# A change to a kernel

A Trainium2 kernel in raw Bass. Each change is traced through the code before it is run; then its result is given, and at the end why.

## The inputs

From the reference program:

~~~python
kernel_name = 'mk_macaron_d1_jaxref_r4_5dcc6d'
~~~

The reference program's inputs, by name, type and shape:

~~~text
L0_attn_x: float32 [2, 2048, 256]
L0_attn_Wq: float32 [256, 256]
L0_attn_bq: float32 [256]
L0_attn_Wk: float32 [256, 256]
L0_attn_bk: float32 [256]
L0_attn_Wv: float32 [256, 256]
L0_attn_bv: float32 [256]
L0_attn_Wo: float32 [256, 256]
L0_attn_bo: float32 [256]
L0_ffn_router_w: float32 [4, 256]
L0_ffn_rn_g: float32 [256]
L0_ffn_rn_b: float32 [256]
L0_ffn_w1: float32 [4, 256, 512]
L0_ffn_ln_g: float32 [4, 512]
L0_ffn_ln_b: float32 [4, 512]
L0_ffn_w2: float32 [4, 512, 256]
L0_ffn_on_g: float32 [256]
L0_ffn_on_b: float32 [256]
~~~

## The kernel

This version passes the check below. Parts that the changes do not touch are left out, as marked.

~~~python
from contextlib import ExitStack
import concourse.bass as bass
from concourse import mybir
ALU = mybir.AluOpType
ACT = mybir.ActivationFunctionType
AX = mybir.AxisListType
F32 = mybir.dt.float32
F16 = mybir.dt.float16
U32 = mybir.dt.uint32
I32 = mybir.dt.int32
RMAX = bass.bass_isa.ReduceOp.max
P = 128
EPS = 1e-5
EPS_GATE = 1e-8
EXPONENT = 0x7F800000
TINY = 2.0 ** -40
# ... lines 17 to 20 left out
def macaron_kernel(nc, x, Wq, bq, Wk, bk, Wv, bv, Wo, bo, router_w, rn_g, rn_b, w1, ln_g, ln_b, w2, on_g, on_b, out):
    NB, T, D = x.shape
    E, _, H = w1.shape
    NT = NB * T // P
    KC = D // P
    HC = H // P
# ... lines 27 to 33 left out
    GT = 16
    GQ = GT // TB
    TO = 8
# ... lines 37 to 45 left out
    slots_in = [nc.dram_tensor(f"slots_in{b}", (E * REG, 2 * D), F16).ap() for b in range(2)]
    w2_kept = nc.dram_tensor("w2_kept", (P, 2 * HC * E * D), F16).ap()
    slots_out = [nc.dram_tensor(f"slots_out{b}", (NJ * S2, D), F32).ap() for b in range(2)]
    with ExitStack() as ctx:
        def sb(name, shape, dt=F32):
            return ctx.enter_context(nc.sbuf_tensor(name, shape, dt))
# ... lines 52 to 54 left out
        bank = [banks[:, i] for i in range(8)]
        X = sb("X", [P, NT, D])
        w1h, w1l = ([[sb(f"w1{part}{c}{m}", [P, E, P], F16) for m in range(HC)] for c in range(KC)] for part in "hl")
        w2all = sb("w2all", [P, 2, HC, E, D], F16)
        w2h, w2l = ([w2all[:, part, k] for k in range(HC)] for part in range(2))
        gramh, graml = ([sb(f"gram{part}{c}", [P, E, D], F16) for c in range(KC)] for part in "hl")
        routw = sb("routw", [P, KC, 2 * E], F16)
        routc = sb("routc", [P, E])
        ong = sb("ong", [P, D])
        onb = sb("onb", [P, D])
        identf = sb("identf", [P, P])
        ident16 = sb("ident16", [P, P], F16)
        upper16 = sb("upper16", [P, P], F16)
        ones16 = sb("ones16", [P, P], F16)
        consts = sb("consts", [P, 4, TB])
        half_, inv_d, eps_, mone = (consts[:, k] for k in range(4))
        nhalf = sb("nhalf", [P, TB])
        before = sb("before", [P, E, E])
        after = sb("after", [P, E, E])
        jrow = sb("jrow", [P, NJ])
        area = sb("area", [P, 101 * 256])
        def at_kb(kb, shape, dt=F32):
            n = 1
            for k in shape:
                n *= k
            words = n if dt == F32 else n // 2
            assert 256 * kb + words <= 101 * 256
            v = area[:, int(256 * kb):int(256 * kb) + words]
            v = v if dt == F32 else v.bitcast(dt)
            names = "abcdef"[:len(shape)]
            if len(shape) == 1:
                return v
            return v.rearrange(f"p ({' '.join(names)}) -> p {' '.join(names)}", **dict(zip(names, shape)))
        gamB = at_kb(0, [E, H])
        w1T = at_kb(8, [2, HC, D])
        w2r = at_kb(16, [E, HC, D])
# ... lines 91 to 93 left out
        Rh = at_kb(0, [2, HC, S2], F16)
        Rl = at_kb(4, [2, HC, S2], F16)
        ysb = at_kb(8, [R_Y, D])
# ... lines 97 to 104 stand in the diff
        hs = at_kb(95, [R_HS, 2, 2, D], F16)
        rnbB = at_kb(84, [KC, P])
        ones = at_kb(80, [P])
# ... lines 108 to 115 left out
        hTa2 = at_kb(94, [2, 2 * KC, P], F16)
# ... lines 117 to 120 left out
        shl = at_kb(8, [2, 2, KC, HPC, CH], F16)
        zst = at_kb(16, [2, 2, KC, P])
        ktok = at_kb(24, [2, 2, TB, D], F16)
        vtok = at_kb(32, [2, 2, TB, D], F16)
        qx = at_kb(40, [2, HPC, KC, 2, P], F16)
# ... lines 126 to 128 left out
        qp = at_kb(68, [KC, 2, BT], F16)
        kp = at_kb(72, [2, KC, 2, BT], F16)
# ... lines 131 to 137 left out
        gamx = sb("gamx", [P, E * HC])
        betx = sb("betx", [P, E * HC])
# ... lines 140 to 145 left out
        mxa = sb("mxa", [P, 4, 4])
        ones4 = sb("ones4", [4, P])
        sumgb = sb("sumgb", [P, 1])
        big = sb("big", [P, 6])
        capn = sb("capn", [P, 6])
        q = sb("q", [P, 6])
        qi = sb("qi", [P, 6])
        sc = sb("sc", [P, 8])
        epsq, bscale, kappa, aev, iys, gscale = (sc[:, k:k + 1] for k in (0, 1, 2, 4, 5, 7))
        qc, q1, qr, q2, qa, sa = (q[:, k:k + 1] for k in range(6))
        wTh = sb("wTh", [P, 3, KC, D], F16)
        wTl = sb("wTl", [P, 3, KC, D], F16)
# ... lines 158 to 163 left out
        xst = sb("xst", [P, GQ, TB, 6])
        xmv = sb("xmv", [P, GQ, TB, 2])
        xve = sb("xve", [P, GQ, TB])
        xrs = sb("xrs", [P, GQ, TB])
        xnr = sb("xnr", [P, GQ, TB])
        r2t = sb("r2t", [P, GQ, TB])
# ... lines 170 to 177 left out
        m01 = sb("m01", [P, TO, E], F16)
# ... lines 179 to 184 left out
        spos = sb("spos", [P, 2, 2, TO], U32)
        padf = sb("padf", [P, E])
        padp = sb("padp", [P, 2, E], I32)
        zrow = sb("zrow", [P, 2 * D], F16)
# ... lines 189 to 204 left out
        pos = sb("pos", [P, 2, 2, GT], U32)
# ... lines 206 to 212 left out
        s12 = sb("s12", [P, 2, 2, 2], F16)
# ... lines 214 to 220 left out
        hTh = sb("hTh", [P, KC, BT], F16)
        hTl = sb("hTl", [P, KC, BT], F16)
# ... lines 223 to 225 left out
        l_w128, l_w2, l_gam, l_bet, l_betr, l_rw, l_on = (sem(n) for n in (
            "l_w128", "l_w2", "l_gam", "l_bet", "l_betr", "l_rw", "l_on"))
        l_hT = [sem(f"l_slots_T{r}") for r in range(R_HT)]
        l_hs = [sem(f"l_slots{r}") for r in range(R_HS)]
        st_y = [sem(f"stored_slots{r}") for r in range(R_Y)]
        g_y = [sem(f"gathered{r}") for r in range(R_C)]
        sc_h = [sem(f"scattered{k}") for k in range(GO)]
        sc_p = [sem(f"pads_written{b}") for b in range(2)]
        s_out = sem("stored")
        (p_id, p_k, p_m, p_ws, p_c, p_mx, p_mt, p_md, p_mb, p_q, p_gam, p_w1g, p_w1h, p_w1l, p_w2h, p_w2l, p_wt, p_wtc,
         p_g, p_gh, p_gl, p_rt, p_rc, p_rw, p_on) = (sem("p_" + n) for n in (
            "identity", "constants", "m", "less_row", "centred", "maxima", "maxima_T", "maxima_diag", "maxima_all", "q",
            "gam", "w1g", "w1h", "w1l", "w2h", "w2l", "wt", "wtc", "g", "gh", "gl", "rt", "rc", "rw", "on"))
        (r_mv, r_rs, r_nr, r_v2, r_r2, r_hh, r_hl, r_T, r_hT, r_L, r_lgd, r_ex, r_m, r_pre, r_cnt, r_sp, r_pad, r_tab,
         r_pos, r_gate) = (sem("r_" + n) for n in (
            "stats", "rstd", "norm_ready", "var_again", "rstd_again", "rows_high", "rows_low", "rows_T_psum", "rows_T",
            "logits_psum", "logits_less_max", "exp", "chosen", "prefix_psum", "prefix_copied", "slots_found",
            "pads_found", "tables", "positions", "gates"))
        r_xb = [sem(f"r_x_with_bias{b}") for b in range(2)]
        (b_h2, b_U, b_var, b_ve, b_sd, b_s12, b_sdT, b_sdr, b_A, b_Rh, b_Rl, b_O, b_Y) = (
            sem("b_" + n) for n in (
                "h2", "gram_psum", "var", "var_guarded", "stds", "std_parts", "std_T_psum",
# ... lines 248 to 260 left out
        g_y3 = [sem(f"gathered_last{k}") for k in range(GQ)]
# ... lines 262 to 266 left out
        def wait(eng, s, value):
            if value > 0:
                eng.wait_ge(s, value)
# ... lines 270 to 283 left out
        OFFSET_AT = 14
# ... lines 285 to 302 left out
        def turned(i):
            return i if i < 2 * GT else max(2 * GT, i - GT)
# ... lines 305 to 311 stand in the diff
            return bank[7] if O % 2 == 0 else bank[6]
        def token_bank(i):
# ... lines 314 to 330 left out
        def quad_in(c):
            return 2 * GQ + (c - 4) // TB if c % TB == 0 and 0 <= (c - 4) // TB < GQ else None
        @block.sync
        def _(sp):
            def load_x(k):
                sp.dma_start(X[:, k * TB:(k + 1) * TB, :], x_t[:, k * TB:(k + 1) * TB, :]).then_inc(l_x[k], 16)
            for k in range(GQ):
# ... lines 338 to 341 left out
            for e in range(0, E, 2):
                sp.dma_start(w2r[:, e:e + 2], w2[e:e + 2].rearrange("e (c p) n -> p e c n", p=P)).then_inc(l_w2, 16)
            sp.wait_ge(p_ws, E)
            sp.dma_start(betR[:, :, :].rearrange("p e n -> p (e n)"),
                         ln_b.rearrange("(a e) n -> a (e n)", a=1)).then_inc(l_betr, 16)
            for d, v in ((ong, on_g), (onb, on_b)):
                sp.dma_start(d[:, :], v.rearrange("(a n) -> a n", a=1).to_broadcast([P, D])).then_inc(l_on, 16)
            for k in range(GQ, NBLK):
# ... lines 350 to 352 left out
                             allow_slow_non_contiguous=True).then_inc(l_att, 16)
            for d, v in ((bvB, bv), (boB, bo)):
                sp.dma_start(d[:, :], v.rearrange("(a n) -> a n", a=1).to_broadcast([P, D])).then_inc(l_att, 16)
            def pads(G):
                sp.wait_ge(r_pad, G + 1)
                if G >= 2:
                    sp.wait_ge(b_h2, NJ * (G - 1))
                    sp.wait_ge(b_U, NJ * (G - 1))
                for e in range(E):
                    row = sp.value_load(padp[0:1, G % 2, e:e + 1], min_val=0, max_val=(E - 1) * REG + GT * P)
# ... lines 363 to 389 left out
            def mixture(f):
# ... lines 391 to 394 left out
                if f == 0:
# ... lines 396 to 402 left out
                    sp.wait_ge(p_w2h, HC)
                    sp.wait_ge(p_w2l, HC)
# ... lines 405 to 445 left out
        def _(pool):
# ... lines 447 to 454 left out
            pool.memset(mx[:, :, :], 0.0).then_inc(p_id, 1)
# ... lines 456 to 472 left out
            pool.iota(jrow[:, :], pattern=[[1, NJ]], base=0, channel_multiplier=0,
                      allow_small_or_imprecise_dtypes=True).then_inc(p_k, 1)
# ... lines 475 to 484 left out
            def quad_rstd(Q):
                pool.wait_ge(r_mv, Q + 1)
                pool.tensor_tensor(xrs[:, Q % GQ], xve[:, Q % GQ], nhalf[:, :], ALU.pow).then_inc(r_rs, 1)
            def quad_again(Q):
                pool.wait_ge(r_v2, Q + 1)
                cols = slice(Q % GQ * TB, (Q % GQ + 1) * TB)
                pool.tensor_tensor(r2[:, cols], r2t[:, Q % GQ], nhalf[:, :], ALU.pow).then_inc(r_r2, 1)
# ... lines 492 to 524 left out
            def route(G):
                Q0 = GQ * G
# ... lines 527 to 530 left out
                for Q in range(Q0 + 2, Q0 + GQ):
                    quad_rstd(Q)
                for Q in range(Q0 + 2, Q0 + GQ):
                    quad_again(Q)
# ... lines 535 to 544 stand in the diff
                if f == 0:
                    route(G)
                quad_rstd(GQ * (G + 1))
                pair_std(p0)
                pair_std(p0 + 1)
                for p in range(p0, p0 + NP):
                    g, j = group(p)
                    if g == G and j % 2 == 0 and j // 2 < GQ:
                        quad_again(GQ * (G + 1) + j // 2)
# ... lines 554 to 561 left out
                    if g == G and j % 2 == 1 and j // 2 + 1 < GQ:
                        quad_rstd(GQ * (G + 1) + j // 2 + 1)
# ... lines 564 to 574 left out
                if f == 1:
# ... lines 576 to 579 left out
                    last_rstd(GQ - 1)
# ... lines 581 to 593 left out
            def clear():
                pool.wait_ge(p_w1l, KC * HC)
                pool.wait_ge(r_L, 2 * GT)
                pool.memset(qx.rearrange("p b a c d t -> p (b a c d t)").bitcast(F32), 0.0).then_inc(a_zero, 1)
            def rs(n):
# ... lines 599 to 603 left out
                pool.tensor_tensor(f[:, 1], me, mo, ALU.subtract)
# ... lines 605 to 619 left out
            def key_low(n):
                wait(pool, a_kh, n + 1)
                pool.tensor_tensor(kp[:, n % 2, :, 1], kf, kp[:, n % 2, :, 0], ALU.subtract).then_inc(a_kl, 1)
            def score_low(c, m):
                wait(pool, a_sh, KC * c + (m + 1))
                wait(pool, a_y, c - 1)
                pool.tensor_tensor(shl[:, c % 2, 1, m], sm[:, m], shl[:, c % 2, 0, m], ALU.subtract).then_inc(a_sl, 1)
# ... lines 627 to 658 left out
        def _(dve):
            step = Steps(dve, dve_done)
            def quad_norm(Q):
                b, k = Q % GQ, Q % NBLK
                if Q < NBLK:
                    dve.wait_ge(l_x[k], 16)
                else:
                    dve.wait_ge(a_x, TB * (k + 1))
                wait(dve, r_hh, TB * (Q - GQ + 1))
                for t in range(TB):
                    last = dve.bn_stats(xst[:, b, t, :], X[:, k * TB + t, :])
                step(last)
                for t in range(TB):
                    last = dve.bn_aggr(xmv[:, b, t, :], xst[:, b, t, :])
                step(last)
                dve.tensor_scalar(xve[:, b], xmv[:, b, :, 1], EPS, None, ALU.add).then_inc(r_mv, 1)
            def quad_factors(Q):
                b = Q % GQ
                dve.wait_ge(r_rs, Q + 1)
                wait(dve, r_r2, Q - GQ + 1)
# ... lines 679 to 683 left out
            def row_low(i):
                dve.wait_ge(r_hh, i + 1)
                dve.tensor_tensor(rows_of(i)[:, 1], h_of(i), rows_of(i)[:, 0], ALU.subtract).then_inc(r_hl, 1)
            def logits(O):
                ts = slice(O % GO * TO, (O % GO + 1) * TO)
                dve.wait_ge(r_L, TO * (O + 1))
                dve.wait_ge(r_r2, 2 * O + 2)
                step(dve.scalar_tensor_tensor(out=lga[:, :, :],
                                              in0=logit_bank(O)[:, 0:TO * E].rearrange("p (t e) -> p t e", e=E),
                                              scalar=qi[:, 2:3], in1=r2[:, ts].unsqueeze(2).to_broadcast([P, TO, E]),
                                              op0=ALU.mult, op1=ALU.mult))
                step(dve.tensor_tensor(lgc[:, :, :], lga[:, :, :], routc[:, :].unsqueeze(1).to_broadcast([P, TO, E]),
                                       ALU.add))
                step(dve.tensor_reduce(lmax[:, :], lgc[:, :, :], AX.X, ALU.max))
                dve.tensor_tensor(lgd[:, :, :], lgc[:, :, :], lmax[:, :].unsqueeze(2).to_broadcast([P, TO, E]),
                                  ALU.subtract).then_inc(r_lgd, 1)
            def choose(O):
                ts = slice(O % GO * TO, (O % GO + 1) * TO)
                dve.wait_ge(r_ex, O + 1)
                other = ex[:, ts].unsqueeze(2).to_broadcast([P, TO, E, E])
                own = ex[:, ts].unsqueeze(3).to_broadcast([P, TO, E, E])
                dve.tensor_tensor(gt[:, :, :, :], other, own, ALU.is_gt)
                step(dve.tensor_tensor(ge[:, :, :, :], other, own, ALU.is_ge))
                for m, mask in ((gt, after), (ge, before)):
                    last = dve.tensor_tensor(m[:, :, :, :], m[:, :, :, :],
                                             mask[:, :, :].unsqueeze(1).to_broadcast([P, TO, E, E]), ALU.mult)
                step(last)
                step(dve.tensor_tensor(gt[:, :, :, :], gt[:, :, :, :], ge[:, :, :, :], ALU.add))
                step(dve.tensor_reduce(rank[:, ts], gt[:, :, :, :], AX.X, ALU.add))
                dve.tensor_scalar(m01[:, :, :], rank[:, ts], 1.5, None, ALU.is_lt).then_inc(r_m, 1)
                for k in range(2):
                    last = dve.tensor_scalar(pick[:, k, ts], rank[:, ts], float(k), None, ALU.is_equal)
                step(last)
            def place(O):
                b = O % 2
                ts = slice(O % GO * TO, (O % GO + 1) * TO)
                dve.wait_ge(r_pre, O + 1)
                dve.tensor_copy(pre[:, :, :].rearrange("p t e -> p (t e)"),
                                logit_bank(O)[:, P:P + (TO + 1) * E]).then_inc(r_cnt, 1)
                dve.wait_ge(r_cnt, O + 1)
                if O % GO == 0:
                    step(dve.memset(carry[:, :], 0.0))
                step(dve.tensor_tensor(slot[:, ts], pre[:, 0:TO, :], carry[:, :].unsqueeze(1).to_broadcast([P, TO, E]),
                                       ALU.add))
                step(dve.tensor_tensor(rslot[:, :, :], slot[:, ts],
                                       regbase[:, :].unsqueeze(1).to_broadcast([P, TO, E]), ALU.add))
                dve.tensor_tensor(carry[:, :], carry[:, :], pre[:, TO, :], ALU.add)
                step(dve.tensor_tensor(spick[:, :, :, :], pick[:, :, ts],
                                       rslot[:, :, :].unsqueeze(1).to_broadcast([P, 2, TO, E]), ALU.mult))
                step(dve.tensor_reduce(sposf[:, :, :], spick[:, :, :, :], AX.X, ALU.add))
                if O >= 2:
                    dve.wait_ge(sc_h[(O - 2) % GO], 32 * TO * ((O - 2) // GO + 1))
                dve.tensor_copy(spos[:, b], sposf[:, :, :]).then_inc(r_sp, 1)
            def tables(G):
                b = G % 2
                step(dve.tensor_tensor(padf[:, :], carry[:, :], regbase[:, :], ALU.add))
                dve.tensor_copy(padp[:, b], padf[:, :]).then_inc(r_pad, 1)
                dve.memset(first[:, 0:1], 0.0)
                step(dve.tensor_scalar(ntl[:, :], carry[:, :], 1.0 / S2, (S2 - 1) / 2 / S2, ALU.mult, ALU.add))
                step(dve.tensor_scalar(ntl[:, :], ntl[:, :], ROUND, None, ALU.add))
                step(dve.tensor_scalar(ntl[:, :], ntl[:, :], ROUND, None, ALU.subtract))
                for e in range(1, E + 1):
                    step(dve.tensor_tensor(first[:, e:e + 1], first[:, e - 1:e], ntl[:, e - 1:e], ALU.add))
                step(dve.tensor_tensor(ecmp, jrow[:, :].unsqueeze(2).to_broadcast([P, NJ, E - 1]),
                                       first[:, 1:E].unsqueeze(1).to_broadcast([P, NJ, E - 1]), ALU.is_ge))
                dve.tensor_tensor(eprod, ecmp, ntl[:, 0:E - 1].unsqueeze(1).to_broadcast([P, NJ, E - 1]), ALU.mult)
                dve.tensor_scalar(valid, jrow[:, :], first[:, E:E + 1], None, ALU.is_lt)
                step(dve.tensor_reduce(esum, ecmp, AX.X, ALU.add))
                step(dve.tensor_reduce(isum, eprod, AX.X, ALU.add))
                step(dve.tensor_tensor(isum, jrow[:, :], isum, ALU.subtract))
                step(dve.scalar_tensor_tensor(out=isum, in0=isum, scalar=float(S2), in1=valid, op0=ALU.mult,
                                              op1=ALU.mult))
                dve.tensor_copy(etab[:, b, :], esum)
                step(dve.scalar_tensor_tensor(out=valid, in0=esum, scalar=float(REG), in1=isum, op0=ALU.mult, op1=ALU.add))
                dve.tensor_copy(rtab[:, b, :], valid).then_inc(r_tab, 1)
# ... lines 759 to 765 left out
            def gates(G):
# ... lines 767 to 772 left out
                step(dve.reciprocal(rden, den))
                step(dve.scalar_tensor_tensor(out=es, in0=es, scalar=kappa, in1=rden.unsqueeze(2).to_broadcast([P, GT, E]),
# ... lines 775 to 777 left out
            def twice_low(p):
                dve.wait_ge(l_hs[p % R_HS], 16 * (p // R_HS + 1))
                wait(dve, b_var, 2 * p)
                dve.scalar_tensor_tensor(out=h2, in0=hs[:, p % R_HS, :, 1], scalar=2.0,
                                         in1=hs[:, p % R_HS, :, 0], op0=ALU.mult, op1=ALU.add).then_inc(b_h2, 1)
            def variances(p):
# ... lines 784 to 787 left out
                for k in range(2):
                    dve.tensor_tensor_reduce(out=junk[:, k], in0=bank[5][:, k * D:(k + 1) * D], in1=h2[:, k], scale=1.0,
# ... lines 790 to 794 left out
            def std_parts(p):
# ... lines 796 to 799 left out
                dve.scalar_tensor_tensor(out=s12[:, p % 2, 1], in0=sd, scalar=1.0 / STD_SHIFT,
                                         in1=s12[:, p % 2, 0], op0=ALU.mult, op1=ALU.subtract).then_inc(b_s12, 1)
            def relu_low(p, k):
                dve.wait_ge(b_Rh, 2 * p + k + 1)
                ms = slice(2 * k, 2 * k + 2)
                dve.scalar_tensor_tensor(out=Rl[:, p % 2, ms].rearrange("p m t -> p (m t)"), in0=bank[k][:, :],
                                         scalar=0.0, in1=Rh[:, p % 2, ms].rearrange("p m t -> p (m t)"),
                                         op0=ALU.max, op1=ALU.subtract).then_inc(b_Rl, 1)
            def add_offset(Q):
                dve.wait_ge(r_hh, TB * (Q + 1))
                x = X[:, Q % NBLK * TB:(Q % NBLK + 1) * TB, :]
                dve.tensor_tensor(x, x, onb[:, :].unsqueeze(1).to_broadcast([P, TB, D]),
                                  ALU.add).then_inc(r_xb[Q // GQ % 2], 1)
# ... lines 813 to 824 left out
            def token_out(i):
                r, b, t = i % R_C, i % 2, i % NT
                acc = out_of(i)[2]
                step(dve.scalar_tensor_tensor(out=acc[:, r], in0=acc[:, r], scalar=amv[:, b, 0:1], in1=ong[:, :],
                                              op0=ALU.subtract, op1=ALU.mult))
                dve.wait_ge(c_rs, i + 1)
                dve.wait_ge(r_xb[i // GT % 2], i // GT // 2 * GQ + i % GT // TB + 1)
                dve.scalar_tensor_tensor(out=X[:, t, :], in0=acc[:, r], scalar=ars[:, b:b + 1], in1=X[:, t, :],
                                         op0=ALU.mult, op1=ALU.add).then_inc(c_x, 1)
            def max_row(k):
                dve.wait_ge(p_mt, k + 1)
                step(dve.tensor_reduce(mxr[:, k:k + 1], max_bank(k)[0:4, 0:P], AX.X, ALU.max))
                dve.tensor_scalar(mxd[:, k, :], identf[0:4, 0:4], mxr[:, k:k + 1], None, ALU.mult).then_inc(p_md, 1)
            def max_everywhere(k):
                dve.wait_ge(p_mb, k + 1)
                step(dve.tensor_copy(mxa[:, k, :], max_bank(k)[:, P:P + 4]))
            def all_max(k):
                max_row(k)
                max_everywhere(k)
            def chain(O):
# ... lines 845 to 858 stand in the diff
                    for c in range(KC):
                        last = dve.tensor_scalar(rnbB[:, c, :], ones[:, :], rnbc[:, c:c + 1], None, ALU.mult)
# ... lines 861 to 864 left out
                    last.then_inc(p_rc, 1)
                    dve.wait_ge(p_rc, 1)
                    dve.tensor_reduce(mx[:, 0, 0:1], rwg[:, :, :].rearrange("p c e -> p (c e)"), AX.X, ALU.max,
                                      apply_absolute_value=True).then_inc(p_mx, 1)
                    all_max(0)
                    step(dve.tensor_copy(big[:, 2:3], mxa[:, 0, 0:1]))
                    scales(2, 3)
                    step(dve.tensor_scalar(routw[:, :, 0:E], rwg[:, :, :], qr, None, ALU.mult))
                    dve.scalar_tensor_tensor(out=routw[:, :, E:2 * E], in0=rwg[:, :, :], scalar=qr,
                                             in1=routw[:, :, 0:E], op0=ALU.mult, op1=ALU.subtract).then_inc(p_rw, 1)
                    dve.wait_ge(p_rt, 2)
                    dve.tensor_copy(routc[:, :], bank[7][:, 2 * P:2 * P + E]).then_inc(p_rc, 1)
                def centre(e):
# ... lines 878 to 881 left out
                    dve.tensor_tensor(w1r[:, e], w1r[:, e], w128[:, e].unsqueeze(1).to_broadcast([P, KC, H]),
                                      ALU.subtract).then_inc(p_ws, 1)
# ... lines 884 to 890 stand in the diff
                                                 apply_absolute_value=True)
                    step(last)
                    dve.wait_ge(l_bet, 16 * 2)
# ... lines 894 to 900 stand in the diff
                    scales(0, 2)
                    step(dve.tensor_scalar(gscale, qc, qc, 1.0 / H, ALU.mult, ALU.mult))
                    dve.tensor_scalar(epsq, qc, qc, EPS, ALU.mult, ALU.mult)
                    dve.tensor_scalar(sc[:, 3:4], qc, qi[:, 1:2], None, ALU.mult)
                    dve.tensor_scalar(bscale, q1, qi[:, 0:1], STD_SHIFT, ALU.mult, ALU.mult).then_inc(p_q, 1)
                    dve.wait_ge(p_q, 1)
                def with_gamma(e):
                    dve.wait_ge(p_wt, 2 * e + 2)
                    dve.wait_ge(p_gam, 1)
                    step(dve.tensor_tensor(w1r[:, e], w1r[:, e], gamB[:, e, :].unsqueeze(1).to_broadcast([P, KC, H]),
                                           ALU.mult))
                    if e == 0:
                        dve.wait_ge(l_betr, 16)
                    dve.tensor_scalar(w1r[0:1, e, 1, :], betR[:, e, :], bscale[0:1], None,
                                      ALU.mult).then_inc(p_w1g, 1)
                def gram_low(e):
                    dve.wait_ge(p_gh, e + 1)
                    for c in range(KC):
                        last = dve.scalar_tensor_tensor(out=graml[c][:, e, :], in0=bank[4 + e % 2][:, c * D:(c + 1) * D],
                                                        scalar=gscale, in1=gramh[c][:, e, :],
                                                        op0=ALU.mult, op1=ALU.subtract)
                    last.then_inc(p_gl, 1)
                def w1_low(c, m):
# ... lines 924 to 944 stand in the diff
                router_weights()
                quad_norm(0)
                quad_norm(1)
                quad_factors(0)
                quad_factors(1)
                quad_norm(2)
                quad_norm(3)
                row_lows(0, 2)
                quad_factors(2)
                quad_factors(3)
                row_lows(2, 4)
                centre(0)
                row_lows(4, 6)
                centre(1)
                row_lows(6, 8)
                centre(2)
                chain(0)
# ... lines 962 to 1002 stand in the diff
                    out = j - C_AT - 1 if not here else -1
                    if here and j % 2 == 0 and j // 2 < GQ:
                        quad_factors(Q1 + j // 2)
                    if here and octet(j, 1) is not None:
                        choose(O1 + octet(j, 1))
                    if here and j == OCTET_AT[-1] + 2:
                        tables(G + 1)
                    if here and j == 0:
                        positions(G)
                    if here and j == OCTET_AT[-1] + 3:
# ... lines 1013 to 1017 left out
                    if here:
# ... lines 1019 to 1021 left out
                    if here and j == 0:
                        gates(G)
                    if here and j == OCTET_AT[-1] + 3:
# ... lines 1025 to 1027 left out
                    if p + 2 < p0 + NP:
                        std_parts(p + 2)
                    if here and octet(j, 0) is not None:
# ... lines 1031 to 1036 stand in the diff
                    relu_low(p, 1)
                    if here and octet(j, 1) is not None:
                        place(O1 + octet(j, 1))
# ... lines 1040 to 1043 left out
                if f == 1:
                    last_sums(0)
                    for k in range(1, GQ):
                        last_sums(k)
                        last_outs(k - 1)
                    last_outs(GQ - 1)
# ... lines 1050 to 1064 left out
            def last_outs(k):
                ts = range(TB * k, TB * (k + 1))
                for t in ts:
                    last = dve.scalar_tensor_tensor(out=yA3[:, t], in0=yA3[:, t], scalar=amv3[:, t, 0:1], in1=ong[:, :],
                                                    op0=ALU.subtract, op1=ALU.mult)
                step(last)
                dve.wait_ge(c_rs, 3 * GT + k + 1)
                dve.wait_ge(r_xb[1], 2 * GQ)
# ... lines 1073 to 1075 left out
            def ahead(second, j):
                if not second and j == 14:
                    attention_maxima()
                if not second and j == 15:
                    max_row(3)
# ... lines 1081 to 1096 left out
            def hT_low(n):
                for c in range(KC):
                    wait(dve, s_hTh, KC * n + (c + 1))
                    dve.tensor_tensor(hTl[:, c, :], bank[6 + c][:, :], hTh[:, c, :],
                                      ALU.subtract).then_inc(s_hTl, 1)
            def attention_maxima():
# ... lines 1103 to 1106 left out
                last.then_inc(p_mx, 1)
            def attention_scales():
                max_everywhere(3)
                step(dve.tensor_scalar(big[:, 4:5], mxa[:, 3, 0:1], TINY_ATT, None, ALU.max))
                step(dve.tensor_tensor(sumgb[:, :], mxa[:, 3, 1:2], mxa[:, 3, 2:3], ALU.max))
# ... lines 1112 to 1122 left out
                dve.tensor_scalar(bvB[:, :], bvB[:, :], sa, None, ALU.mult).then_inc(p_q, 1)
            def weight_low(k):
                dve.wait_ge(a_wh, k + 1)
                dve.scalar_tensor_tensor(out=wTl[:, k].rearrange("p c n -> p (c n)"), in0=bank[6 + k % 2][:, :],
                                         scalar=qa, in1=wTh[:, k].rearrange("p c n -> p (c n)"),
                                         op0=ALU.mult, op1=ALU.subtract).then_inc(a_wl, 1)
# ... lines 1129 to 1136 left out
            def ktok_low(n):
                wait(dve, a_kt, 2 * n + 2)
                dve.tensor_copy(ktok[:, n % 2, 1].rearrange("p t d -> p (t d)"),
                                bank[7][:, :].bitcast(F16)).then_inc(a_ktl, 1)
# ... lines 1141 to 1149 left out
            def value_low(n):
                wait(dve, a_vh, n + 1)
                dve.tensor_tensor(vtok[:, n % 2, 1], vf, vtok[:, n % 2, 0], ALU.subtract).then_inc(a_vl, 1)
# ... lines 1153 to 1231 left out
        def _(act):
# ... lines 1233 to 1239 left out
            def row(i):
                Q, t, G = i // TB, i % GT, i // GT
                b, k = Q % GQ, i % TB
# ... lines 1243 to 1253 left out
            def row_T(i):
                act.wait_ge(r_T, turned(i) + 1)
                wait(act, r_L, i - 3)
                act.activation(hTa[:, i % 4].rearrange("p c t -> p (c t)"), token_bank(i)[:, 0:D].bitcast(F16),
# ... lines 1258 to 1262 left out
            def std_row(p):
                act.wait_ge(b_sdT, p + 1)
                act.activation(hT[0:1, p % R_HT, 1::2, :],
                               bank[4][0:1, D:2 * D].bitcast(F16).rearrange("p (k t) -> p k t", k=2),
# ... lines 1267 to 1291 left out
            def tokens(lo, hi):
                for i in range(lo, hi):
                    row(i)
                    if i > lo:
                        row_T(i - 1)
                row_T(hi - 1)
            def weights():
                def centre(e):
                    act.wait_ge(p_m, e + 1)
                    for c in range(KC):
                        act.activation(w1r[:, e, c, :], w1r[:, e, c, :], ACT.Identity,
                                       bias=nmean[:, e * KC + c:e * KC + c + 1]).then_inc(p_c, 1)
                def w1T_copy(e):
                    for b in range(2):
                        act.wait_ge(p_wt, 2 * e + b + 1)
                        if e >= 2 and b == 0:
                            act.wait_ge(p_g, e - 1)
                        act.activation(w1T[:, e % 2, 2 * b:2 * b + 2, :].rearrange("p c n -> p (c n)"),
# ... lines 1310 to 1315 stand in the diff
                    last.then_inc(p_gh, 1)
                def w1_high(c, m):
                    act.wait_ge(p_w1g, E)
                    act.activation(w1h[c][m][:, :, :], w1r[:, :, c, m * P:(m + 1) * P], ACT.Copy).then_inc(p_w1h, 1)
                def w2_high(k):
                    act.wait_ge(p_q, 2)
                    act.activation(w2h[k][:, :, :], w2r[:, :, k, :], ACT.Copy, scale=q2).then_inc(p_w2h, 1)
                tokens(0, 4)
                centre(0)
                tokens(4, 6)
                centre(1)
# ... lines 1327 to 1345 stand in the diff
                    for m in range(HC):
                        w1_high(c, m)
                for k in range(HC):
# ... lines 1349 to 1419 left out
            def weight_high(k):
                act.wait_ge(a_w, k + 1)
                act.wait_ge(p_q, 3)
# ... lines 1423 to 1520 left out
        def _(pe):
            def w1_T(e):
                pe.wait_ge(p_c, KC * e + KC)
                for b in range(2):
                    wait(pe, p_wtc, 2 * e + b - 2)
                    for j in range(2):
                        for c in range(KC):
                            last = pe.transpose(bank[(2 * e + b) % 3][:, j * D + c * P:j * D + (c + 1) * P],
                                                w1r[:, e, c, (2 * b + j) * P:(2 * b + j + 1) * P], identf[:, :])
                    last.then_inc(p_wt, 1)
# ... lines 1531 to 1537 stand in the diff
                    for k in range(HC):
                        last = pe.matmul(bank[4 + e % 2][:, c * D:(c + 1) * D], w1T[:, e % 2, k, c * P:(c + 1) * P],
                                         w1T[:, e % 2, k, :], start=(k == 0), stop=(k == HC - 1))
                last.then_inc(p_g, 1)
# ... lines 1542 to 1550 stand in the diff
            def maxima_all(k):
                pe.wait_ge(p_md, k + 1)
                pe.matmul(max_bank(k)[:, P:P + 4], ones4[:, :], mxd[:, k, :], start=True, stop=True).then_inc(p_mb, 1)
            def row_T(i):
                pe.wait_ge(r_hl, i + 1)
                wait(pe, r_hT, turned(i))
                if i == 0:
                    pe.wait_ge(p_k, 1)
                o = token_bank(i)[:, 0:D].bitcast(F16)
# ... lines 1560 to 1564 left out
            def router(i):
# ... lines 1566 to 1570 left out
                if j == 0:
                    wait(pe, r_cnt, O - 1)
# ... lines 1573 to 1592 left out
            def tokens(lo, hi):
                for i in range(lo, hi):
                    row_T(i)
                    if i > lo:
                        router(i - 1)
                router(hi - 1)
            def weights():
                pe.wait_ge(p_id, 1)
# ... lines 1601 to 1604 left out
                maxima_T(0)
                maxima_all(0)
# ... lines 1607 to 1611 left out
                pe.wait_ge(p_rc, 2)
                tokens(0, 4)
                w1_T(0)
                tokens(4, 6)
                w1_T(1)
                tokens(6, 8)
                w1_gram(0)
# ... lines 1619 to 1632 stand in the diff
            def expert(p):
                G, J = group(p)
                if J == 0:
                    pe.wait_ge(r_tab, G + 1)
                return pe.value_load(etab[0:1, G % 2, J:J + 1], min_val=0, max_val=E - 1)
            def grams(p, e):
# ... lines 1639 to 1645 stand in the diff
                    for c in range(KC):
                        pe.matmul(o, a[:, c], gramh[c][:, bass.ds(e, 1), :], start=(c == 0), stop=False)
                        last = pe.matmul(o, a[:, c], graml[c][:, bass.ds(e, 1), :], start=False, stop=(c == KC - 1))
                last.then_inc(b_U, 1)
            def std_T(p, i):
# ... lines 1651 to 1653 left out
                o = bank[4][0:1, D:2 * D].bitcast(F16)
# ... lines 1655 to 1659 left out
            def layer1(p, k, e):
                pe.wait_ge(b_sdr, p + 1)
                wait(pe, b_Rl, 2 * (p - 1) + k + 1)
                if p == 0:
                    pe.wait_ge(p_w1l, KC * HC)
# ... lines 1665 to 1672 left out
            def layer2(p, s, e):
                pe.wait_ge(b_Rl, 2 * p + 2)
                wait(pe, b_Y, 2 * (p - 1) + s + 1)
                if p == 0:
                    pe.wait_ge(p_w2l, HC)
# ... lines 1678 to 1681 left out
                for k in range(HC):
                    pe.matmul(o, Rh[:, p % 2, k, rows], w2h[k][:, bass.ds(e, 1), :], start=(k == 0), stop=False)
                    pe.matmul(o, Rh[:, p % 2, k, rows], w2l[k][:, bass.ds(e, 1), :], start=False, stop=False)
                    last = pe.matmul(o, Rl[:, p % 2, k, rows], w2h[k][:, bass.ds(e, 1), :], start=False,
                                     stop=(k == HC - 1))
                last.then_inc(b_O, 1)
            def mixture(f):
# ... lines 1689 to 1698 left out
                for p in range(p0, p0 + NP):
                    g, j = group(p)
                    here = g == G
                    tiles = routed(j) if here else ()
# ... lines 1703 to 1706 left out
                    if p + 1 < p0 + NP:
                        std_T(p + 1, i1 + (ROUTED[min(j, len(ROUTED) - 1)] if here else GT))
                    if here and j >= 1:
# ... lines 1710 to 1713 left out
                    if here and octet(j, 1) is not None:
# ... lines 1715 to 1749 left out
            def weight_T(k):
                if k == 0:
                    pe.wait_ge(p_q, 3)
# ... lines 1753 to 1923 left out
~~~

## The check

Each version is built for the chip and then run in the instruction-level simulator with its race detector on. The run must end, and the outputs must be finite and agree with the reference within bounds. A version can fail by a data race, a semaphore race, a deadlock, NaN or inf, wrong values, a read of memory that it has not written, or a refusal by the build. The simulator fills memory that was never written with NaN and refuses most reads of bytes that still belong to an earlier tile.

## Change 1, to the kernel above

~~~diff
--- before.py
+++ after.py
@@ -97,8 +97,8 @@
         yA = at_kb(12, [R_C, D])
         yB = at_kb(15, [R_C, D])
         acc = at_kb(18, [R_C, D])
-        h2 = at_kb(21, [2, D])
-        junk = at_kb(23, [2, D], F16)
+        h2 = at_kb(32, [2, D])
+        junk = at_kb(34, [2, D], F16)
         hrow = at_kb(56, [GT, 2, D], F16)
         hTa = at_kb(80, [4, 2 * KC, P], F16)
         hT = at_kb(85, [R_HT, 2 * KC, S2], F16)
@@ -305,7 +305,7 @@
         def out_of(i):
             return (yA1, yB1, acc1) if i // GT == 1 else (yA, yB, acc)
         def max_bank(k):
-            return bank[7] if k in (0, 3) else bank[5]
+            return bank[7]
         def logit_bank(O):
             if O // GO == 2:
                 return bank[5][:, D + 48 * (O % 2):2 * D]
@@ -535,10 +535,8 @@
                 for t in range(GT):
                     if t < TO:
                         pool.wait_ge(r_hT, t + TO)
-                    elif t - TO <= E:
-                        wait(pool, p_w1g, t - TO)
-                    else:
-                        pool.wait_ge(p_gl, t - TO - 2 if t < GT - 1 else E)
+                    if t in (TO + 3, TO + 5):
+                        pool.wait_ge(p_gl, 3 + (t - TO - 3) // 2)
                     scatter(GT * G + t)
             def mixture(f):
                 G, p0 = 2 * f, f * NP
@@ -845,14 +843,28 @@
                 logits(O)
                 choose(O)
                 place(O)
+            def scales(lo, hi):
+                step(dve.tensor_scalar(big[:, lo:hi], big[:, lo:hi], TINY, None, ALU.max))
+                step(dve.reciprocal(q[:, lo:hi], big[:, lo:hi]))
+                step(dve.tensor_tensor(q[:, lo:hi], q[:, lo:hi], capn[:, lo:hi], ALU.mult))
+                step(dve.tensor_scalar(q[:, lo:hi].bitcast(U32), q[:, lo:hi].bitcast(U32), EXPONENT, None,
+                                       ALU.bitwise_and))
+                step(dve.reciprocal(qi[:, lo:hi], q[:, lo:hi]))
+            def output_scale():
+                max_everywhere(2)
+                step(dve.tensor_copy(big[:, 3:4], mxa[:, 2, 0:1]))
+                scales(3, 4)
+                dve.tensor_scalar(kappa, sc[:, 3:4], qi[:, 3:4], None, ALU.mult).then_inc(p_q, 1)
+            def w2_low(k):
+                dve.wait_ge(p_w2h, k + 1)
+                dve.scalar_tensor_tensor(out=w2l[k][:, :, :], in0=w2r[:, :, k, :], scalar=q2, in1=w2h[k][:, :, :],
+                                         op0=ALU.mult, op1=ALU.subtract).then_inc(p_w2l, 1)
+            def last_norm():
+                dve.wait_ge(l_on, 32)
+                dve.tensor_scalar(ong[:, :], ong[:, :], 0.5, None, ALU.mult)
+                dve.tensor_scalar(onb[:, :], onb[:, :], 0.5, None, ALU.mult).then_inc(p_on, 1)
+                dve.wait_ge(p_on, 1)
             def weights():
-                def scales(lo, hi):
-                    step(dve.tensor_scalar(big[:, lo:hi], big[:, lo:hi], TINY, None, ALU.max))
-                    step(dve.reciprocal(q[:, lo:hi], big[:, lo:hi]))
-                    step(dve.tensor_tensor(q[:, lo:hi], q[:, lo:hi], capn[:, lo:hi], ALU.mult))
-                    step(dve.tensor_scalar(q[:, lo:hi].bitcast(U32), q[:, lo:hi].bitcast(U32), EXPONENT, None,
-                                           ALU.bitwise_and))
-                    step(dve.reciprocal(qi[:, lo:hi], q[:, lo:hi]))
                 def router_weights():
                     dve.wait_ge(l_rw, 48)
                     dve.wait_ge(p_id, 1)
@@ -884,7 +896,7 @@
                     dve.wait_ge(p_ws, e + 1)
                     step(dve.tensor_reduce(rsum[:, ks], w1r[:, e], AX.X, ALU.add))
                     dve.tensor_scalar(nmean[:, ks], rsum[:, ks], -1.0 / H, None, ALU.mult).then_inc(p_m, 1)
-                def hidden_scales():
+                def hidden_maxima():
                     for e in range(E):
                         dve.wait_ge(p_c, KC * e + KC)
                         last = dve.tensor_reduce(mxw[:, e:e + 1], w1r[:, e].rearrange("p c n -> p (c n)"), AX.X, ALU.max,
@@ -894,7 +906,8 @@
                     for j, a in ((0, mxw[:, :]), (1, gamx[:, :]), (2, betx[:, :])):
                         last = dve.tensor_reduce(mx[:, 1, j:j + 1], a, AX.X, ALU.max, apply_absolute_value=True)
                     last.then_inc(p_mx, 1)
-                    all_max(1)
+                def hidden_scales():
+                    max_everywhere(1)
                     step(dve.tensor_scalar(big[:, 0:1], mxa[:, 1, 0:1], TINY, None, ALU.max))
                     step(dve.tensor_tensor(sumgb[:, :], mxa[:, 1, 1:2], mxa[:, 1, 2:3], ALU.add))
                     step(dve.tensor_tensor(big[:, 1:2], big[:, 0:1], sumgb[:, :], ALU.mult))
@@ -924,21 +937,13 @@
                     dve.wait_ge(p_w1h, HC * c + m + 1)
                     dve.tensor_tensor(w1l[c][m][:, :, :], w1r[:, :, c, m * P:(m + 1) * P], w1h[c][m][:, :, :],
                                       ALU.subtract).then_inc(p_w1l, 1)
-                def w2_low(k):
-                    dve.wait_ge(p_w2h, k + 1)
-                    dve.scalar_tensor_tensor(out=w2l[k][:, :, :], in0=w2r[:, :, k, :], scalar=q2, in1=w2h[k][:, :, :],
-                                             op0=ALU.mult, op1=ALU.subtract).then_inc(p_w2l, 1)
-                def output_scale():
+                def output_maxima():
                     dve.wait_ge(l_w2, 16 * 2)
                     for k in range(2):
                         last = dve.tensor_reduce(mxw[:, k:k + 1], w2r[:, 2 * k:2 * k + 2].rearrange("p e t d -> p (e t d)"),
                                                  AX.X, ALU.max, apply_absolute_value=True)
                     step(last)
                     dve.tensor_reduce(mx[:, 2, 0:1], mxw[:, 0:2], AX.X, ALU.max).then_inc(p_mx, 1)
-                    all_max(2)
-                    step(dve.tensor_copy(big[:, 3:4], mxa[:, 2, 0:1]))
-                    scales(3, 4)
-                    dve.tensor_scalar(kappa, sc[:, 3:4], qi[:, 3:4], None, ALU.mult).then_inc(p_q, 1)
                 def row_lows(lo, hi):
                     for t in range(lo, hi):
                         row_low(t)
@@ -962,41 +967,51 @@
                 row_lows(8, 10)
                 centre(3)
                 row_lows(10, 12)
+                hidden_maxima()
+                tables(0)
+                max_row(1)
+                row_lows(12, 14)
                 hidden_scales()
-                row_lows(12, 16)
-                chain(1)
-                tables(0)
+                row_lows(14, 16)
+                gram_low(0)
+                gram_low(1)
                 with_gamma(0)
+                logits(1)
                 with_gamma(1)
-                gram_low(0)
+                choose(1)
                 with_gamma(2)
-                gram_low(1)
+                place(1)
                 with_gamma(3)
+                output_maxima()
                 gram_low(2)
+                quad_norm(GQ)
                 gram_low(3)
-                for c in range(KC):
-                    for m in range(HC):
-                        w1_low(c, m)
-                output_scale()
-                for k in range(HC):
-                    w2_low(k)
-                dve.wait_ge(l_on, 32)
-                dve.tensor_scalar(ong[:, :], ong[:, :], 0.5, None, ALU.mult)
-                dve.tensor_scalar(onb[:, :], onb[:, :], 0.5, None, ALU.mult).then_inc(p_on, 1)
-                dve.wait_ge(p_on, 1)
+                for m in range(HC):
+                    w1_low(0, m)
+                max_row(2)
+                for m in range(HC):
+                    w1_low(1, m)
             def mixture(f):
                 G, p0 = 2 * f, f * NP
                 i0, Q1, O1 = GT * G, GQ * (G + 1), GO * (G + 1)
                 if f == 0:
                     weights()
-                quad_norm(Q1)
+                    output_scale()
+                else:
+                    quad_norm(Q1)
                 twice_low(p0)
                 variances(p0)
                 twice_low(p0 + 1)
                 std_parts(p0)
                 variances(p0 + 1)
+                if f == 0:
+                    w2_low(0)
+                    w2_low(1)
                 twice_low(p0 + 2)
                 std_parts(p0 + 1)
+                if f == 0:
+                    w2_low(2)
+                    w2_low(3)
                 for p in range(p0, p0 + NP):
                     g, j = group(p)
                     here = g == G
@@ -1031,6 +1046,8 @@
                         logits(O1 + octet(j, 0))
                     if here and j % 2 == 1 and j // 2 + 1 < GQ:
                         quad_norm(Q1 + j // 2 + 1)
+                    if here and f == 0 and j == OFFSET_AT:
+                        last_norm()
                     if here and OFFSET_AT <= j < OFFSET_AT + GQ:
                         add_offset(Q1 - GQ + j - OFFSET_AT)
                         add_offset(Q1 + j - OFFSET_AT)
@@ -1310,6 +1327,8 @@
                                        bank[(2 * e + b) % 3][:, :], ACT.Copy).then_inc(p_wtc, 1)
                 def gram_high(e):
                     act.wait_ge(p_g, e + 1)
+                    if e == 0:
+                        act.wait_ge(p_q, 1)
                     for c in range(KC):
                         last = act.activation(gramh[c][:, e, :], bank[4 + e % 2][:, c * D:(c + 1) * D], ACT.Copy,
                                               scale=gscale)
@@ -1327,19 +1346,19 @@
                 w1T_copy(0)
                 tokens(6, 8)
                 centre(2)
+                w1T_copy(1)
                 exps(0)
                 tokens(8, 10)
-                w1T_copy(1)
                 centre(3)
-                tokens(10, 16)
+                w1T_copy(2)
+                tokens(10, 12)
+                w1T_copy(3)
+                tokens(12, 16)
+                gram_high(0)
+                gram_high(1)
                 act.wait_ge(l_gam, 16)
-                act.wait_ge(p_q, 1)
                 act.activation(gamB[:, :, :], gamB[:, :, :], ACT.Copy, scale=q1).then_inc(p_gam, 1)
-                gram_high(0)
                 exps(1)
-                w1T_copy(2)
-                gram_high(1)
-                w1T_copy(3)
                 gram_high(2)
                 gram_high(3)
                 for c in range(KC):
@@ -1531,7 +1550,7 @@
             def w1_gram(e):
                 pe.wait_ge(p_wtc, 2 * e + 2)
                 if e == 1:
-                    pe.wait_ge(p_q, 1)
+                    pe.wait_ge(p_rc, 1)
                 if e >= 2:
                     pe.wait_ge(p_gl, e - 1)
                 for c in range(KC):
@@ -1542,9 +1561,9 @@
             def maxima_T(k):
                 pe.wait_ge(p_mx, k + 1)
                 if k == 1:
-                    pe.wait_ge(p_rc, 1)
+                    pe.wait_ge(r_cnt, 1)
                 if k == 2:
-                    pe.wait_ge(p_gl, E)
+                    pe.wait_ge(p_q, 1)
                 if k == 3:
                     pe.wait_ge(r_cnt, 2 * GO)
                 pe.transpose(max_bank(k)[0:4, 0:P], mx[:, k, :], identf[:, :]).then_inc(p_mt, 1)
@@ -1619,14 +1638,14 @@
                 prefix(0)
                 tokens(8, 10)
                 w1_T(2)
+                w1_gram(1)
                 tokens(10, 12)
+                w1_T(3)
                 maxima_T(1)
                 maxima_all(1)
                 tokens(12, 16)
-                w1_gram(1)
+                w1_gram(2)
                 prefix(1)
-                w1_T(3)
-                w1_gram(2)
                 w1_gram(3)
                 maxima_T(2)
                 maxima_all(2)
@@ -1639,7 +1658,7 @@
                 pe.wait_ge(l_hT[p % R_HT], 32 * (p // R_HT + 1))
                 wait(pe, b_var, 2 * p)
                 if p == 0:
-                    pe.wait_ge(p_q, 2)
+                    pe.wait_ge(p_gl, E)
                 for s in range(2):
                     o = bank[5][:, s * D:(s + 1) * D]
                     a = hT[:, p % R_HT, :, s * P:(s + 1) * P]
~~~

### Trace

1. The diff, in order.
 - `h2` moves from 21 to 32 and `junk` from 23 to 34 in `area`.
 - `max_bank(k)` becomes bank 7 for every k.
 - Pool's first scatter loop waits on `p_gl` at t = 11 and 13, and no longer on `p_w1g`.
 - DVE: `scales`, `output_scale`, `w2_low` and `last_norm` leave `weights`. `hidden_scales` and `output_scale` split from their maxima. The call list is reordered: `tables(0)`, `logits(1)`, `choose(1)`, `place(1)` and `quad_norm(GQ)` all move.
 - DVE `mixture`: `output_scale` and `w2_low` come before the loop, and `last_norm` at j == 14.
 - ACT: the order of `w1T_copy` and `gram_high` changes, and `gram_high(0)` waits on `p_q`.
 - PE: `w1_gram(1)` waits on `p_rc`; `maxima_T` waits on `r_cnt` or `p_q`; the call order changes; `grams` waits on `p_gl` instead of `p_q`.

2. `h2` at 32. D is 256, so `h2` fills 32 to 34 and `junk` 34 to 35. `w2r = at_kb(16, [E, HC, D])` with E = 4 and HC = 4 is 4096 words, 16 to 32, so the new `h2` is clear of `w2r`. That is needed, because `w2_low` now reads `w2r` after `twice_low(p0)`. `vtok` at 32 is an attention buffer, and its ordering against mixture(1) lies in lines left out. The home of `w1r` is left out as well. If it covers 32, its last ACT readers are closed by `dve.wait_ge(p_w1h, HC * c + m + 1)` and its last DVE readers precede the steps of `output_scale`.

3. Late reads of `w2r` against `yB` (15 to 18) and `acc` (18 to 21). Can a gather land before `w2_low(3)`? The gathered rows come from layer 2, and `layer2` has `pe.wait_ge(p_w2l, HC)` at p == 0. This orders them.

4. Bank 7 for k = 1. Octet 0 uses bank 7: logits in columns 0 to 31 and the prefix in 128 to 163. The last DVE read is the `pre` copy in `place(0)`, which increments `r_cnt`; `maxima_T(1)` waits for `r_cnt` 1. For k = 2, the DVE read of k = 1 is in `max_everywhere(1)`, before `p_q` reaches 1, and `maxima_T(2)` waits for that. Octet 2 also uses bank 7. Its rows need `row_low(16)`, which DVE runs after `max_everywhere(2)` in `output_scale`, and `pe.wait_ge(r_hl, i + 1)` carries the order.

5. Banks 4 and 5. `w1_gram(1)` drops its wait on `p_q`; bank 5 no longer holds maxima, so the wait had lost its purpose. `w1_gram(2)` needs `p_gl` 1 and `w1_gram(3)` needs `p_gl` 2. `grams(0)` waits for `p_gl` 4, which covers both the bank 5 reads and all `graml` writes; `gramh` writes precede those through `p_gh`.

6. Is there a deadlock among ACT, PE and DVE? ACT `w1T_copy(2)` needs `p_g` 1 (`w1_gram(0)`, after PE `tokens(6, 8)`) and `p_wt` 5 and 6 (`w1_T(2)`, which needs `p_c` 6 and `p_wtc` 2 and 3). ACT `w1T_copy(3)` needs `p_g` 2; `w1_gram(1)` needs `p_wtc` 4, from `w1T_copy(1)`. PE `w1_T(3)` needs `p_wtc` 4, then 5. PE `maxima_T(1)` needs `p_mx` 2, from `hidden_maxima`, which needs `p_c` 8, from ACT `centre(3)`. DVE `gram_low(0)` follows `row_lows(14, 16)`, and ACT `gram_high(0)` follows `tokens(12, 16)`. No cycle appears.

7. `quad_norm(GQ)` early: Q = 4, b = 0. It needs `l_x[4]` and `r_hh` 4. `r_hh` 4 means the first four rows used quad 0's factors, so slot 0 is free. Mixture(0) no longer calls `quad_norm(Q1)`, so `r_mv` still counts once per quad.

8. `tables(0)`: has everything it reads been written with its final value? The old order was `chain(1)`, then `tables(0)`. The new one is `hidden_maxima()`, `tables(0)`, `max_row(1)`, `row_lows(12, 14)`, ... `logits(1)`, `choose(1)`, ... `place(1)`. `tables` reads `carry`: `dve.tensor_tensor(padf[:, :], carry[:, :], regbase[:, :], ALU.add)` and `ntl` from `carry * 1.0 / S2`. `place(O)` is what adds each octet: `dve.tensor_tensor(carry[:, :], carry[:, :], pre[:, TO, :], ALU.add)`. Group 0 has GT = 16 tiles, two octets of TO = 8. At the new call only `place(0)` has run, so `carry` holds the counts of tiles 0 to 7.

9. With numbers: each token picks two experts, so tiles 0 to 7 give 8 * 128 * 2 = 2048 choices, and the whole group 4096. With a near-even router, `carry` is about 512 per expert at the call and about 1024 after `place(1)`. With S2 = 256, `ntl` comes to about 2 or 3 tiles per expert instead of 4 or 5. The sum of `ntl` must cover 4096 rows in the right result; the early table covers only about half.

10. Does a later line repair this? The next `tables` call printed is `tables(G + 1)` in the mixture loop, for group 1 and the other half of `etab`. In the printed code group 0's table is never rebuilt. `r_tab` still counts one per group, so the PE `expert(p)` wait is met and takes the short table.

11. What follows? Jobs j at or past `first[E]` have `valid` 0, so `isum` becomes 0 and they read the start of expert 3's region. Slots of tiles 8 to 15 past `ntl * S2` are never read by their own expert. The position of such a token is formed from `slot` and, apparently, `first` (`positions` is left out), and falls past its own expert's tiles. Those outputs are finite but belong to other rows. `padp` is also short: SP writes zero rows at `carry + regbase`, which are the slots where tiles 8 to 15 scatter.

12. Could that be reported as a race first? SP's pad DMAs and Pool's scatters of tiles 8 to 15 now hit the same rows of `slots_in`. The Trainium skill says nothing orders DMAs on different queues but a semaphore. Whether `pads` waits for the scatters is in lines left out, and the destination rows are known only at run time, so this stays possible. NaN looks unlikely, as the rows read are scattered or padded. A hang does not arise, as every count is unchanged.

13. Remaining places. `last_norm` at j == 14 precedes `add_offset` in the same iteration; the readers of `ong` are `token_out`, whose first call is at a line left out, and `last_outs`, in mixture(1). The `gram_high(0)` wait on `p_q` covers `gscale`. The moved `w2_low` follows `output_scale`, and `w2_high` waits for `p_q` 2.

14. Weighing. The short table is certain on every schedule: group 0 is laid out from half its tokens, with no wait violated. A DRAM overlap between pads and scatters is the second candidate. The forecast is finite but wrong outputs.

Verdict before the run: it gives wrong values (chance of passing: 4 in 100).

### Result

The version failed with a data race.

~~~text
RaceCondition: Single-core race (core 0)
WRITE(slots_in0) without proper synchronization with prior op WRITE(slots_in0) that updates pads_written0 to 48, but this WRITE only waited on pads_written0 >= 0. Both are SDMA packets (numbered per (queue, engine) ring, over the whole run, in the order their producers registered them): prior is packets on HWDGE queue of SP (qSPDynamicHW) engines 0,1,2,3,4,5,6,7,8,9,10,11,12,13,14,15 (#27 on engine 0); current is packet #16 on SWDGE queue 0 (qPoolDynamic) engine 0: different DMA queues, and nothing but a waited semaphore orders packets across queues. Remedy: wait the earlier DMA's semaphore be [cut]
Prior Instruction I-120 :  SP DMACopy out=[dt.float16@slots_in0_set:R[SP_tmp_118][[512, 128], [65536, 2], [1, 512]], R64[SP_bcreg1_lo:SP_bcreg1_hi]] in=[dt.float16@zrow_set:[[512, 128], [0, 2], [1, 512]], R64[SP_bcreg1_lo:SP_bcreg1_hi]] queue=qSPDynamicHW mode=Copy oob_is_err=True cce_op=AluOpType.bypass single_packet=False ant_dge_precooked=True  update:S[pads_written0]+=16
Current Instruction I-3020 :  PL DMACopy out=[dt.float16@slots_in0_set:[[512, 9216], [1, 512]]] in=[dt.float16@area_set+32768:[[51712, 128], [1, 512]], dt.uint32@spos_set+16:[[32, 128], [1, 1]], R[Pool_last_index_3018]] queue=qPoolDynamic mode=Copy oob_is_err=True cce_op=AluOpType.bypass single_packet=False ant_dge_precooked=False  update:S[scattered1]+=16
~~~

## Trying a fix

Step 8 found the early `tables(0)`, and step 12 its overlap: pads I-120 to `slots_in0` (`pads_written0`) follow a `carry` without octet 1, so tile 8's scatter I-3020 (`spos_set+16`, `scattered1`) hits their rows. `tables(0)` belongs after `place(1)`.

~~~diff
--- before.py
+++ after.py
@@ -969,5 +969,4 @@
                 row_lows(10, 12)
                 hidden_maxima()
-                tables(0)
                 max_row(1)
                 row_lows(12, 14)
@@ -982,4 +981,5 @@
                 with_gamma(2)
                 place(1)
+                tables(0)
                 with_gamma(3)
                 output_maxima()
~~~

With both octets in `carry`, the pads start behind the last scattered row of each expert, so the rows are disjoint, and `etab` and `rtab` cover all 16 tiles. `r_pad` and `r_tab` still count once per group. `tables` has no external wait, and nothing before `place(1)` needs its result, so no cycle is expected. The remaining risk is a fault of the larger reordering, in a left-out line, that the race hid. Chance of passing: 85 in 100.

The patched version passed the check.

The pass confirms that moving `tables(0)` behind `place(1)` cures the fault (not run on a chip). It adds no wait, so Pool's scatters and SP's pads may still be in flight together. What it gives up is the early table alone; the rest of the reordering stays. A wait in `pads` for the scatters would not serve instead: the pads would then zero up to 256 of octet 1's rows per expert, and the table would stay short. That the pads begin exactly behind the scattered rows also rests on the prefix, whose lines are left out, and the one run does not prove each left-out line.

## Why change 1 failed

The rule that decides comes from the message and the Trainium skill: DMAs on different queues are not ordered by themselves; a waited completion semaphore orders them. Before the change, `chain(1)` preceded `tables(0)`, so each expert's pad began after its rows from all sixteen tiles; disjoint rows, not a wait, likely protected these writes. Results on a chip would suffer too, since zeros may replace rows, and group 0's table is short regardless.

The trace in hindsight. Step 11 even named the clash: `padp` points at "the slots where tiles 8 to 15 scatter". Step 12 then called the race only "possible", because the rows are known at run time, and step 14 ranked wrong values first.

No run-time value was needed: pads and slots both start from the same `carry`, `padf` by adding `regbase`, `slot` by adding the prefix. One tile brings an expert at most 128 rows, so tile 8's rows fall inside the 256 padded ones that the message shows (`[512, 128], [65536, 2]`).

The printed head of `pads` showed `sp.wait_ge(r_pad, G + 1)` and further waits only for `G >= 2`; a layout with disjoint rows needs no scatter wait there. Steps 9 and 10 remain right about the table: wrong outputs would have been the second fault, though the run stopped before outputs were compared. The patched version builds the table from both octets.

To carry over. When a step that turns a running count into addresses moves ahead of a step that still adds to it, check whether writes that relied on disjoint rows now overlap. If they are DMAs and neither waits for the other's completion, forecast the race before the wrong values; sharing a queue would not order two writes either.
